# A change to a kernel

A Trainium2 kernel in Tile for eight cores. Each change is traced through the code before it is run; then its result is given, and at the end why.

## The inputs

From the reference program:

~~~python
kernel_name = 'mk_xattn_ffn_d2_seqx_r8_82fae3'
~~~

The reference program's inputs, by name, type and shape, before any split over the cores:

~~~text
x: bfloat16 [64, 128, 128]
ctx_1024: bfloat16 [64, 120, 128]
L0_xattn_W: bfloat16 [128, 128]
L0_xattn_b: bfloat16 [128]
L0_ffn_gate_w: bfloat16 [128, 8]
L0_ffn_sh_gate: bfloat16 [128, 256]
L0_ffn_sh_up: bfloat16 [128, 256]
L0_ffn_sh_down: bfloat16 [256, 128]
L0_ffn_rt_gate: bfloat16 [8, 128, 256]
L0_ffn_rt_up: bfloat16 [8, 128, 256]
L0_ffn_rt_down: bfloat16 [8, 256, 128]
L1_xattn_Wq: bfloat16 [128, 128]
L1_xattn_bq: bfloat16 [128]
L1_xattn_Wk: bfloat16 [128, 128]
L1_xattn_bk: bfloat16 [128]
L1_xattn_Wv: bfloat16 [128, 128]
L1_xattn_bv: bfloat16 [128]
L1_ffn_W_in: bfloat16 [2040, 128]
L1_ffn_b_in: bfloat16 [2040]
L1_ffn_W_out: bfloat16 [128, 2040]
~~~

## The kernel

This version passes the check below.

~~~python
import numpy as np
from concourse import mybir
from concourse.libnrt import PhysicalAddress, get_dma_mask_from_physical, logical_to_physical_core_id
N_GROUPS = 2
GT = 4
M = 120
BIG = 2.0**30
def input_shard_spec():
    s = (("core_a", "core_b", "hbm"), None, None)
    return {"x": s, "ctx_1024": s}
def _tree_tables():
    inner = np.zeros((128, 128), np.float32)
    leaf = np.zeros((128, 128), np.float32)
    for n in range(255):
        col = inner[:, n] if n < 127 else leaf[:, n - 127]
        k, rights = n, 0
        while k:
            up, right = (k - 1) // 2, (k - 1) % 2
            col[up] = BIG if right else -BIG
            rights += right
            k = up
        col[127] = -BIG * rights
    return inner, leaf
def kernel(tc, ins, outs):
    nc = tc.nc
    f32, bf16, fp16 = mybir.dt.float32, mybir.dt.bfloat16, mybir.dt.float16
    Act, Alu, AX = mybir.ActivationFunctionType, mybir.AluOpType, mybir.AxisListType
    out = outs[0]
    V, S, T, G = nc.vector, nc.scalar, nc.tensor, nc.gpsimd
    tree_i, tree_l = _tree_tables()
    sel = np.zeros((128, 8, 128), np.float32)
    for e in range(8):
        sel[e, e, :] = 1.0
    const = np.concatenate(
        [np.eye(128, dtype=np.float32), tree_i, tree_l, sel.reshape(128, 1024)], axis=1
    )
    const_dram = nc.inline_tensor(const.astype(mybir.dt.np(bf16)), name="consts")
    rank8 = np.tile(8.0 - np.arange(8, dtype=np.float32), (128, 4, 1))
    rank_dram = nc.inline_tensor(rank8.reshape(128, 32), name="rank8")
    import contextlib
    with contextlib.ExitStack() as stack:
        wp = stack.enter_context(tc.sbuf_pool(name="weights", bufs=1))
        sp = stack.enter_context(tc.sbuf_pool(name="work", bufs=2))
        pp = stack.enter_context(tc.psum_pool(name="psum", bufs=6))
        pa = stack.enter_context(tc.psum_pool(name="psum_acc", bufs=2))
        xin = wp.tile([128, 8, 128], bf16, name="xin")
        ctx = wp.tile([M, 8, 132], bf16, name="ctx")
        cst = wp.tile([128, 128 * 3 + 1024], bf16, name="cst")
        for g in range(2):
            b = slice(4 * g, 4 * g + 4)
            nc.sync.dma_start(out=xin[:, b, :], in_=ins["x"][b].rearrange("b t h -> t b h"))
        nc.scalar.dma_start(out=ctx[:, :, 0:128], in_=ins["ctx_1024"].rearrange("b m h -> m b h"))
        nc.sync.dma_start(out=cst[:], in_=const_dram[:, :])
        w0 = wp.tile([128, 128], bf16, name="w0")
        nc.scalar.dma_start(out=w0[:], in_=ins["L0_xattn_W"][:, :])
        vecs = wp.tile([128, 3], bf16, name="vecs")
        for i, k in enumerate(("L0_xattn_b", "L1_xattn_bq", "L1_xattn_bk")):
            nc.scalar.dma_start(out=vecs[:, i : i + 1], in_=ins[k].rearrange("(h o) -> h o", o=1))
        wqkv = wp.tile([128, 3, 128], bf16, name="wqkv")
        for i, k in enumerate(("L1_xattn_Wq", "L1_xattn_Wk", "L1_xattn_Wv")):
            nc.scalar.dma_start(out=wqkv[:, i, :], in_=ins[k][:, :])
        bv = wp.tile([128, 128], bf16, name="bv")
        nc.scalar.dma_start(out=bv[:], in_=ins["L1_xattn_bv"].rearrange("(o h) -> o h", o=1).broadcast_to([128, 128]))
        gw = wp.tile([128, 8], bf16, name="gw")
        nc.sync.dma_start(out=gw[:], in_=ins["L0_ffn_gate_w"][:, :])
        rank = wp.tile([128, 4, 8], f32, name="rank")
        nc.sync.dma_start(out=rank[:], in_=rank_dram[:, :].rearrange("p (a b) -> p a b", a=4))
        shg = wp.tile([128, 256], bf16, name="shg")
        shu = wp.tile([128, 256], bf16, name="shu")
        shd = wp.tile([128, 2, 128], bf16, name="shd")
        nc.sync.dma_start(out=shg[:], in_=ins["L0_ffn_sh_gate"][:, :])
        nc.sync.dma_start(out=shu[:], in_=ins["L0_ffn_sh_up"][:, :])
        nc.sync.dma_start(out=shd[:], in_=ins["L0_ffn_sh_down"].rearrange("(c i) h -> i c h", c=2))
        rtg = wp.tile([128, 8, 256], bf16, name="rtg")
        rtu = wp.tile([128, 8, 256], bf16, name="rtu")
        rtd = wp.tile([128, 16, 128], bf16, name="rtd")
        nc.sync.dma_start(out=rtg[:], in_=ins["L0_ffn_rt_gate"].rearrange("e h i -> h e i"))
        nc.sync.dma_start(out=rtu[:], in_=ins["L0_ffn_rt_up"].rearrange("e h i -> h e i"))
        nc.sync.dma_start(out=rtd[:], in_=ins["L0_ffn_rt_down"].rearrange("e (c i) h -> i (e c) h", c=2))
        win_i = wp.tile([128, 8, 128], bf16, name="win_i")
        win_l = wp.tile([128, 8, 128], bf16, name="win_l")
        wv = ins["L1_ffn_W_in"].rearrange("(p n) d -> n p d", p=8)
        nc.sync.dma_start(out=win_i[0:127], in_=wv[0:127])
        nc.sync.dma_start(out=win_l[:], in_=wv[127:255])
        wout = wp.tile([128, 2040], bf16, name="wout")
        nc.sync.dma_start(out=wout[:], in_=ins["L1_ffn_W_out"][:, :])
        bin8 = wp.tile([128, 256], bf16, name="bin8")
        V.memset(bin8[:], 0.0)
        nc.sync.dma_start(out=bin8[0:8, 0:255], in_=ins["L1_ffn_b_in"].rearrange("(p n) -> p n", p=8))
        ident = cst[:, 0:128]
        tri_i = cst[:, 128:256]
        tri_l = cst[:, 256:384]
        mhalf = wp.tile([128, GT], f32, name="mhalf")
        V.memset(mhalf[:], -0.5)
        idh = wp.tile([128, 128], fp16, name="idh")
        V.tensor_copy(out=idh[:], in_=ident)
        V.memset(ctx[:, :, 128:129], 1.0)
        def psum(dt=f32, n=512):
            return pp.tile([128, n], dt, name="ps")
        ctxT = wp.tile([128, 8 * M], bf16, name="ctxT")
        t = psum(bf16, 1024)
        for b in range(8):
            T.transpose(t[:, b * M : (b + 1) * M], ctx[:, b, 0:128], ident[0:M, 0:M])
        V.tensor_copy(out=ctxT[:], in_=t[:, 0 : 8 * M])
        b0rep = wp.tile([128, 128], bf16, name="b0rep")
        bqrep = wp.tile([128, 128], fp16, name="bqrep")
        V.tensor_copy(out=b0rep[:], in_=vecs[:, 0:1].broadcast_to([128, 128]))
        V.tensor_copy(out=bqrep[:], in_=vecs[:, 1:2].broadcast_to([128, 128]))
        bk32 = wp.tile([128, 1], f32, name="bk32")
        V.tensor_copy(out=bk32[:], in_=vecs[:, 2:3])
        cwT = wp.tile([128, 8 * M], fp16, name="cwT")
        for h in range(2):
            c = slice(480 * h, 480 * h + 480)
            t = psum()
            T.matmul(t[:, 0:480], w0[:], ctxT[:, c], start=True, stop=True)
            S.copy(out=cwT[:, c], in_=t[:, 0:480])
        scale = float(1.0 / np.sqrt(np.float32(128.0)))
        t = psum(bf16, 1024)
        T.transpose(t[:, 0:128], wqkv[:, 0, :], ident)
        wqT = wp.tile([128, 128], bf16, name="wqT")
        V.tensor_copy(out=wqT[:], in_=t[:, 0:128])
        kpT = wp.tile([128, 8 * M], fp16, name="kpT")
        mT = wp.tile([128, 8 * M], fp16, name="mT")
        for h in range(2):
            c = slice(480 * h, 480 * h + 480)
            t = psum()
            T.matmul(t[:, 0:480], wqkv[:, 1, :], ctxT[:, c], start=True, stop=True)
            V.tensor_scalar(out=kpT[:, c], in0=t[:, 0:480], scalar1=bk32[:], scalar2=scale, op0=Alu.add, op1=Alu.mult)
            t = psum()
            T.matmul(t[:, 0:480], wqT[:], kpT[:, c], start=True, stop=True)
            S.copy(out=mT[:, c], in_=t[:, 0:480])
        vp = wp.tile([M, 8, 132], fp16, name="vp")
        V.memset(vp[:, :, 128:129], 1.0)
        for h in range(2):
            t = psum()
            for j in range(4):
                b = 4 * h + j
                T.matmul(t[0:M, j * 128 : j * 128 + 128], ctxT[:, b * M : (b + 1) * M], wqkv[:, 2, :], start=True, stop=True)
            V.tensor_tensor(
                out=vp[:, 4 * h : 4 * h + 4, 0:128],
                in0=t[0:M, :].rearrange("p (a b) -> p a b", a=4),
                in1=bv[0:M, :].unsqueeze(1).broadcast_to([M, 4, 128]),
                op=Alu.add,
            )
        wiT = wp.tile([128, 8, 128], bf16, name="wiT")
        wlT = wp.tile([128, 8, 128], bf16, name="wlT")
        woTi = wp.tile([128, 8, 128], bf16, name="woTi")
        woTl = wp.tile([128, 8, 128], bf16, name="woTl")
        V.memset(wiT[:, :, 127:128], 0.0)
        G.memset(woTi[:], 0.0)
        thr = wp.tile([128, 8], f32, name="thr")
        bin_i = wp.tile([128, 8], f32, name="bin_i")
        bin_l = wp.tile([128, 8], f32, name="bin_l")
        def prep_tree():
            t = psum(bf16, 1024)
            for p in range(8):
                T.transpose(t[:, p * 128 : p * 128 + 127], win_i[0:127, p, :], ident[0:127, 0:127])
            V.tensor_copy(out=wiT[:, :, 0:127], in_=t[:].rearrange("p (a b) -> p a b", a=8)[:, :, 0:127])
            t = psum(bf16, 1024)
            for p in range(8):
                T.transpose(t[:, p * 128 : p * 128 + 128], win_l[:, p, :], ident)
            S.copy(out=wlT[:].rearrange("p a b -> p (a b)"), in_=t[:])
            t = psum(bf16, 1024)
            for p in range(8):
                T.transpose(t[0:127, p * 128 : p * 128 + 128], wout[:, p * 255 : p * 255 + 127], ident)
            V.tensor_copy(out=woTi[0:127].rearrange("p a b -> p (a b)"), in_=t[0:127])
            t = psum(bf16, 1024)
            for p in range(8):
                T.transpose(t[:, p * 128 : p * 128 + 128], wout[:, p * 255 + 127 : p * 255 + 255], ident)
            S.copy(out=woTl[:].rearrange("p a b -> p (a b)"), in_=t[:])
            t = psum(bf16, 1024)
            T.transpose(t[0:127, 0:128], bin8[:, 0:127], ident)
            T.transpose(t[:, 128:256], bin8[:, 127:255], ident)
            V.memset(thr[:], -1.0)
            V.memset(bin_i[:], 0.0)
            V.tensor_scalar(out=thr[0:127], in0=t[0:127, 0:8], scalar1=-1.0, scalar2=None, op0=Alu.mult)
            V.tensor_copy(out=bin_i[0:127], in_=t[0:127, 0:8])
            V.tensor_copy(out=bin_l[:], in_=t[:, 128:136])
        def layernorm(src):
            st = sp.tile([128, GT, 6], f32, name="st")
            mv = sp.tile([128, GT, 2], f32, name="mv")
            for j in range(GT):
                V.bn_stats(out=st[:, j, :], in_=src[j])
            for j in range(GT):
                V.bn_aggr(out=mv[:, j, :], in_=st[:, j, :])
            rs = sp.tile([128, GT], f32, name="rs")
            ve = sp.tile([128, GT], f32, name="ve")
            G.tensor_scalar_add(out=ve[:], in0=mv[:, :, 1], scalar1=1e-5)
            G.tensor_tensor(out=rs[:], in0=ve[:], in1=mhalf[:], op=Alu.pow)
            xn = sp.tile([128, GT, 128], fp16, name="xn")
            for j in range(GT):
                V.tensor_scalar(
                    out=xn[:, j, :], in0=src[j], scalar1=mv[:, j, 0:1], scalar2=rs[:, j : j + 1],
                    op0=Alu.subtract, op1=Alu.mult,
                )
            return xn
        def transposed(xn, name):
            t = psum(fp16, 512)
            for j in range(GT):
                T.transpose(t[:, j * 128 : j * 128 + 128], xn[:, j, :], idh[:])
            xT = sp.tile([128, 512], fp16, name=name)
            S.copy(out=xT[:], in_=t[:])
            return xT
        def attention(g, src, keyT, biasT, repl, vals, name):
            xn = layernorm(src)
            xT = transposed(xn, "xT")
            sc = psum()
            for j in range(GT):
                b = 4 * g + j
                o = sc[:, j * 128 : j * 128 + M]
                T.matmul(o, xT[:, j * 128 : j * 128 + 128], keyT[:, b * M : (b + 1) * M], start=True, stop=False)
                T.matmul(o, repl[:], biasT[:, b * M : (b + 1) * M], start=False, stop=True)
            sc3 = sc[:].rearrange("p (a b) -> p a b", a=GT)
            mx = sp.tile([128, GT], f32, name="mx")
            V.tensor_reduce(out=mx[:], in_=sc3[:, :, 0:M], axis=AX.X, op=Alu.max, negate=True)
            pr = sp.tile([128, GT, 128], fp16, name="pr")
            for j in range(GT):
                S.activation(out=pr[:, j, 0:M], in_=sc3[:, j, 0:M], func=Act.Exp, bias=mx[:, j : j + 1])
            t = psum(fp16, 512)
            for j in range(GT):
                T.transpose(t[0:M, j * 128 : j * 128 + 128], pr[:, j, 0:M], idh[:])
            pT = sp.tile([M, 512], fp16, name="pT")
            S.copy(out=pT[:], in_=t[0:M, :])
            res = sp.tile([128, GT, 128], f32, name=name)
            ri = sp.tile([128, GT], f32, name="ri")
            for h in range(2):
                o = psum()
                for k in range(2):
                    j = 2 * h + k
                    T.matmul(o[:, k * 256 : k * 256 + 129], pT[:, j * 128 : j * 128 + 128], vals[:, 4 * g + j, 0:129], start=True, stop=True)
                o3 = o[:].rearrange("p (a b) -> p a b", a=2)
                V.reciprocal(out=ri[:, 2 * h : 2 * h + 2], in_=o3[:, :, 128])
                for k in range(2):
                    j = 2 * h + k
                    V.scalar_tensor_tensor(
                        out=res[:, j, :], in0=o3[:, k, 0:128], scalar=ri[:, j : j + 1], in1=src[j],
                        op0=Alu.mult, op1=Alu.add,
                    )
            return res
        def glu(gp, up, name):
            th = sp.tile([128, 512], fp16, name="th")
            S.activation(out=th[:], in_=gp[:], func=Act.Tanh, scale=0.5)
            a = sp.tile([128, 512], f32, name="ga")
            V.scalar_tensor_tensor(out=a[:], in0=th[:], scalar=1.0, in1=gp[:], op0=Alu.add, op1=Alu.mult)
            r = sp.tile([128, 512], bf16, name=name)
            V.scalar_tensor_tensor(out=r[:], in0=a[:], scalar=0.5, in1=up[:], op0=Alu.mult, op1=Alu.mult)
            return r
        def moe(g, x):
            xn = layernorm([x[:, j, :] for j in range(GT)])
            xT = transposed(xn, "xT")
            lg = psum()
            for j in range(GT):
                T.matmul(lg[:, 8 * j : 8 * j + 8], xT[:, j * 128 : j * 128 + 128], gw[:], start=True, stop=True)
            l3 = lg[:, 0:32].rearrange("p (a b) -> p a b", a=GT)
            top = sp.tile([128, GT], f32, name="top")
            V.tensor_reduce(out=top[:], in_=l3, axis=AX.X, op=Alu.max)
            eq = sp.tile([128, GT, 8], f32, name="eq")
            V.tensor_tensor(out=eq[:], in0=l3, in1=top[:].unsqueeze(2).broadcast_to([128, GT, 8]), op=Alu.is_ge)
            V.tensor_tensor(out=eq[:], in0=eq[:], in1=rank[:], op=Alu.mult)
            first = sp.tile([128, GT], f32, name="first")
            V.tensor_reduce(out=first[:], in_=eq[:], axis=AX.X, op=Alu.max)
            hot = sp.tile([128, GT, 128], bf16, name="hot")
            G.memset(hot[:], 0.0)
            V.tensor_tensor(out=hot[:, :, 0:8], in0=eq[:], in1=first[:].unsqueeze(2).broadcast_to([128, GT, 8]), op=Alu.is_equal)
            sg = sp.tile([128, GT], f32, name="sg")
            S.activation(out=sg[:], in_=top[:], func=Act.Tanh, scale=0.5)
            V.tensor_scalar(out=sg[:], in0=sg[:], scalar1=0.5, scalar2=0.5, op0=Alu.mult, op1=Alu.add)
            xs = sp.tile([128, GT, 128], fp16, name="xs")
            for j in range(GT):
                V.tensor_scalar(out=xs[:, j, :], in0=xn[:, j, :], scalar1=sg[:, j : j + 1], scalar2=None, op0=Alu.mult)
            xsT = transposed(xs, "xsT")
            t = psum(bf16, 1024)
            for j in range(GT):
                T.transpose(t[:, j * 128 : j * 128 + 128], hot[:, j, :], ident)
            hotT = sp.tile([128, 512], bf16, name="hotT")
            S.copy(out=hotT[:], in_=t[:, 0:512])
            mk = sp.tile([128, 8, 512], bf16, name="mk")
            xe = sp.tile([128, 8, 512], fp16, name="xe")
            for e in range(8):
                t = psum()
                T.matmul(t[:], cst[:, 384 + e * 128 : 512 + e * 128], hotT[:], start=True, stop=True)
                S.copy(out=mk[:, e, :], in_=t[:])
                V.tensor_tensor(out=xe[:, e, :], in0=xsT[:], in1=mk[:, e, :], op=Alu.mult)
            acc = pa.tile([128, 512], f32, name="acc")
            def down(a, w, first, last):
                for j in range(GT):
                    T.matmul(
                        acc[:, j * 128 : j * 128 + 128], a[:, j * 128 : j * 128 + 128], w,
                        start=first and j == 0, stop=last, skip_group_check=True,
                    )
            for c in range(2):
                gp, up = psum(), psum()
                cs = slice(128 * c, 128 * c + 128)
                T.matmul(gp[:], shg[:, cs], xT[:], start=True, stop=True)
                T.matmul(up[:], shu[:, cs], xT[:], start=True, stop=True)
                a = glu(gp, up, "act")
                down(a, shd[:, c, :], c == 0, False)
            for c in range(2):
                gp, up = psum(), psum()
                cs = slice(128 * c, 128 * c + 128)
                for e in range(8):
                    T.matmul(gp[:], rtg[:, e, cs], xe[:, e, :], start=e == 0, stop=e == 7)
                for e in range(8):
                    T.matmul(up[:], rtu[:, e, cs], xe[:, e, :], start=e == 0, stop=e == 7)
                a = glu(gp, up, "act")
                for e in range(8):
                    ae = sp.tile([128, 512], bf16, name="ae")
                    V.tensor_tensor(out=ae[:], in0=a[:], in1=mk[:, e, :], op=Alu.mult)
                    down(ae, rtd[:, 2 * e + c, :], False, c == 1 and e == 7)
            res = sp.tile([128, GT, 128], f32, name="x2")
            V.tensor_tensor(out=res[:].rearrange("p a b -> p (a b)"), in0=acc[:], in1=x[:].rearrange("p a b -> p (a b)"), op=Alu.add)
            return res
        def tree(g, x, dst):
            xn = layernorm([x[:, j, :] for j in range(GT)])
            xT = transposed(xn, "xT")
            acc = pa.tile([128, 512], f32, name="acc")
            for p in range(8):
                li, ll = psum(), psum()
                T.matmul(li[:], wiT[:, p, :], xT[:], start=True, stop=False, skip_group_check=True)
                T.matmul(ll[:], wlT[:, p, :], xT[:], start=True, stop=False)
                dec = sp.tile([128, 512], bf16, name="dec")
                V.tensor_scalar(out=dec[:], in0=li[:], scalar1=thr[:, p : p + 1], scalar2=None, op0=Alu.is_gt)
                T.matmul(li[:], tri_i, dec[:], start=False, stop=True, skip_group_check=True)
                T.matmul(ll[:], tri_l, dec[:], start=False, stop=True)
                ai = sp.tile([128, 512], bf16, name="ai")
                al = sp.tile([128, 512], bf16, name="al")
                S.activation(out=ai[:], in_=li[:], func=Act.Silu, bias=bin_i[:, p : p + 1])
                S.activation(out=al[:], in_=ll[:], func=Act.Silu, bias=bin_l[:, p : p + 1])
                for q, (a, w) in enumerate(((ai, woTi), (al, woTl))):
                    for j in range(GT):
                        T.matmul(
                            acc[:, j * 128 : j * 128 + 128], a[:, j * 128 : j * 128 + 128], w[:, p, :],
                            start=p == 0 and q == 0 and j == 0, stop=p == 7 and q == 1, skip_group_check=True,
                        )
            V.tensor_tensor(out=dst.rearrange("p a b -> p (a b)"), in0=acc[:], in1=x[:].rearrange("p a b -> p (a b)"), op=Alu.add)
        mine = [wp.tile([128, 4, 128], bf16, name=f"mine{g}") for g in range(2)]
        every = [wp.tile([128, 8, 512], bf16, name=f"every{g}") for g in range(2)]
        ov = out.rearrange("(r g b) t h -> g r t b h", r=8, g=2)
        def to_rank0(cc, g):
            ET = mybir.EngineType
            for arm in tc.SwitchCoreId([ET.Pool, ET.SP], n=256):
                rank = arm.logical % 8
                base = arm.logical - rank
                phys = [logical_to_physical_core_id(base + r, arm.node_id_4, trn_type="TRN2") for r in range(8)]
                masks = [get_dma_mask_from_physical(phys[r], phys[0]) for r in range(8)]
                if rank == 0:
                    nc.sync.dma_start(out=ov[g, 0], in_=mine[g][:])
                    cc.wait_entry_barrier(synchronizes=[every[g][:]])
                    cc.wait_inc(cc.sems[g], sum(m.bit_count() for m in masks[1:]), acquire=[every[g][:]])
                    for r in range(1, 8):
                        nc.sync.dma_start(out=ov[g, r], in_=every[g][:, r, :].rearrange("p (b h) -> p b h", b=4))
                else:
                    pa = PhysicalAddress.from_phys(phys[0], node_id=arm.node_id_4)
                    cc.remote_dma(
                        every[g][:, rank, :], mine[g][:].rearrange("p b h -> p (b h)"), remote_sem=cc.sems[g],
                        pid=pa.pnc, routing_id=pa.rid, dma_engine_mask=masks[rank],
                    )
        x1 = [attention(g, [xin[:, 4 * g + j, :] for j in range(GT)], cwT, ctxT, b0rep, ctx, "x1") for g in range(2)]
        x2 = [moe(g, x1[g]) for g in range(2)]
        prep_tree()
        x3 = [attention(g, [x2[g][:, j, :] for j in range(GT)], mT, kpT, bqrep, vp, "x3") for g in range(2)]
        with tc.collective(replica_groups=[list(range(8))], shared_outs=[e[:] for e in every], sems=2) as cc:
            for g in range(2):
                tree(g, x3[g], mine[g][:])
                to_rank0(cc, g)
~~~

## The check

Each version is built for the chip and then run in the instruction-level simulator with its race detector on. The run must end, and the outputs must be finite and agree with the reference within bounds. A version can fail by a data race, a semaphore race, a deadlock, NaN or inf, wrong values, a read of memory that it has not written, or a refusal by the build. The simulator fills memory that was never written with NaN and refuses most reads of bytes that still belong to an earlier tile. Tile gives a tile its slot at its first write; tiles of one tag take their slots in the order in which the code first writes them, while other ready work may be reordered; a deadlock over slots is found when the kernel is built. The race detector takes semaphore waits and drains, with what follows from them, as order. Queue order serves between TensorE's matmuls and transposes, except in the row-tile case below; on another engine it does not order a compute instruction's write after an earlier compute instruction's read, whatever the distance. It also counts as data races, when nothing orders them, two engines on one PSUM bank and 32-partition quadrant, reads included; two matmuls from different row tiles of one tiling mode into one bank and quadrant; and two Pool instructions in which different Q7 cores both read or both write the same 16 partitions, the cores being counted from each operand's start partition. A wait on an engine's compute instruction covers its earlier compute instructions. Most reads of SBUF or PSUM bytes last written under another tensor's name are refused, padding included.

## Change 1, to the kernel above

~~~diff
--- before.py
+++ after.py
@@ -28,13 +28,15 @@
     out = outs[0]
     V, S, T, G = nc.vector, nc.scalar, nc.tensor, nc.gpsimd
     tree_i, tree_l = _tree_tables()
-    sel = np.zeros((128, 8, 128), np.float32)
+    sel = np.zeros((8, 8, 128), np.float32)
     for e in range(8):
         sel[e, e, :] = 1.0
-    const = np.concatenate(
-        [np.eye(128, dtype=np.float32), tree_i, tree_l, sel.reshape(128, 1024)], axis=1
-    )
-    const_dram = nc.inline_tensor(const.astype(mybir.dt.np(bf16)), name="consts")
+    np_bf, np_h = mybir.dt.np(bf16), mybir.dt.np(fp16)
+    eye = np.eye(128, dtype=np.float32)
+    ident_dram = nc.inline_tensor(eye.astype(np_bf), name="ident")
+    identh_dram = nc.inline_tensor(eye.astype(np_h), name="identh")
+    tri_dram = nc.inline_tensor(np.concatenate([tree_i, tree_l], axis=1).astype(np_bf), name="tri")
+    sel_dram = nc.inline_tensor(sel.reshape(8, 1024).astype(np_bf), name="sel")
     rank8 = np.tile(8.0 - np.arange(8, dtype=np.float32), (128, 4, 1))
     rank_dram = nc.inline_tensor(rank8.reshape(128, 32), name="rank8")
     import contextlib
@@ -43,101 +45,113 @@
         sp = stack.enter_context(tc.sbuf_pool(name="work", bufs=2))
         pp = stack.enter_context(tc.psum_pool(name="psum", bufs=6))
         pa = stack.enter_context(tc.psum_pool(name="psum_acc", bufs=2))
-        xin = wp.tile([128, 8, 128], bf16, name="xin")
-        ctx = wp.tile([M, 8, 132], bf16, name="ctx")
-        cst = wp.tile([128, 128 * 3 + 1024], bf16, name="cst")
-        for g in range(2):
-            b = slice(4 * g, 4 * g + 4)
-            nc.sync.dma_start(out=xin[:, b, :], in_=ins["x"][b].rearrange("b t h -> t b h"))
-        nc.scalar.dma_start(out=ctx[:, :, 0:128], in_=ins["ctx_1024"].rearrange("b m h -> m b h"))
-        nc.sync.dma_start(out=cst[:], in_=const_dram[:, :])
+        xin = [wp.tile([128, GT, 128], bf16, name=f"xin{g}") for g in range(2)]
+        ctx = [wp.tile([M, GT, 132], bf16, name=f"ctx{g}") for g in range(2)]
+        ident = wp.tile([128, 128], bf16, name="ident")
+        idh = wp.tile([128, 128], fp16, name="idh")
         w0 = wp.tile([128, 128], bf16, name="w0")
-        nc.scalar.dma_start(out=w0[:], in_=ins["L0_xattn_W"][:, :])
         vecs = wp.tile([128, 3], bf16, name="vecs")
-        for i, k in enumerate(("L0_xattn_b", "L1_xattn_bq", "L1_xattn_bk")):
-            nc.scalar.dma_start(out=vecs[:, i : i + 1], in_=ins[k].rearrange("(h o) -> h o", o=1))
         wqkv = wp.tile([128, 3, 128], bf16, name="wqkv")
-        for i, k in enumerate(("L1_xattn_Wq", "L1_xattn_Wk", "L1_xattn_Wv")):
-            nc.scalar.dma_start(out=wqkv[:, i, :], in_=ins[k][:, :])
         bv = wp.tile([128, 128], bf16, name="bv")
-        nc.scalar.dma_start(out=bv[:], in_=ins["L1_xattn_bv"].rearrange("(o h) -> o h", o=1).broadcast_to([128, 128]))
         gw = wp.tile([128, 8], bf16, name="gw")
-        nc.sync.dma_start(out=gw[:], in_=ins["L0_ffn_gate_w"][:, :])
+        sel_t = wp.tile([8, 1024], bf16, name="sel_t")
+        tri = wp.tile([128, 256], bf16, name="tri")
         rank = wp.tile([128, 4, 8], f32, name="rank")
-        nc.sync.dma_start(out=rank[:], in_=rank_dram[:, :].rearrange("p (a b) -> p a b", a=4))
         shg = wp.tile([128, 256], bf16, name="shg")
         shu = wp.tile([128, 256], bf16, name="shu")
         shd = wp.tile([128, 2, 128], bf16, name="shd")
-        nc.sync.dma_start(out=shg[:], in_=ins["L0_ffn_sh_gate"][:, :])
-        nc.sync.dma_start(out=shu[:], in_=ins["L0_ffn_sh_up"][:, :])
-        nc.sync.dma_start(out=shd[:], in_=ins["L0_ffn_sh_down"].rearrange("(c i) h -> i c h", c=2))
         rtg = wp.tile([128, 8, 256], bf16, name="rtg")
         rtu = wp.tile([128, 8, 256], bf16, name="rtu")
         rtd = wp.tile([128, 16, 128], bf16, name="rtd")
-        nc.sync.dma_start(out=rtg[:], in_=ins["L0_ffn_rt_gate"].rearrange("e h i -> h e i"))
-        nc.sync.dma_start(out=rtu[:], in_=ins["L0_ffn_rt_up"].rearrange("e h i -> h e i"))
-        nc.sync.dma_start(out=rtd[:], in_=ins["L0_ffn_rt_down"].rearrange("e (c i) h -> i (e c) h", c=2))
         win_i = wp.tile([128, 8, 128], bf16, name="win_i")
         win_l = wp.tile([128, 8, 128], bf16, name="win_l")
+        wout = wp.tile([128, 2040], bf16, name="wout")
+        bin8 = wp.tile([128, 256], bf16, name="bin8")
+        G.memset(bin8[:], 0.0)
+        def load(q, dst, src):
+            q.dma_start(out=dst, in_=src)
+        def load_x(q, g):
+            src = ins["x"][4 * g : 4 * g + 4].rearrange("(q c) (k s) h -> (c k) q (s h)", c=2, s=2)
+            load(q, xin[g][:].rearrange("p (q s) h -> p q (s h)", s=2), src)
+        def load_ctx(q, g):
+            load(q, ctx[g][:, :, 0:128], ins["ctx_1024"][4 * g : 4 * g + 4].rearrange("b m h -> m b h"))
+        Q = nc.sync
+        load_x(Q, 0)
+        load_ctx(S, 0)
+        load(Q, ident[:], ident_dram[:, :])
+        load(S, w0[:], ins["L0_xattn_W"][:, :])
+        load(Q, idh[:], identh_dram[:, :])
+        load(Q, vecs[:, 0:1], ins["L0_xattn_b"].rearrange("(h o) -> h o", o=1))
+        load_x(Q, 1)
+        load_ctx(Q, 1)
+        load(Q, gw[:], ins["L0_ffn_gate_w"][:, :])
+        load(Q, rank[:], rank_dram[:, :].rearrange("p (a b) -> p a b", a=4))
+        load(Q, sel_t[:], sel_dram[:, :])
+        load(Q, shg[:], ins["L0_ffn_sh_gate"][:, :])
+        load(Q, shu[:], ins["L0_ffn_sh_up"][:, :])
+        load(Q, rtg[:], ins["L0_ffn_rt_gate"].rearrange("e h i -> h e i"))
+        load(Q, rtu[:], ins["L0_ffn_rt_up"].rearrange("e h i -> h e i"))
+        load(Q, shd[:], ins["L0_ffn_sh_down"].rearrange("(c i) h -> i c h", c=2))
+        load(Q, rtd[:], ins["L0_ffn_rt_down"].rearrange("e (c i) h -> i (e c) h", c=2))
+        for i, k in enumerate(("L1_xattn_bq", "L1_xattn_bk")):
+            load(Q, vecs[:, i + 1 : i + 2], ins[k].rearrange("(h o) -> h o", o=1))
+        for i, k in enumerate(("L1_xattn_Wq", "L1_xattn_Wk", "L1_xattn_Wv")):
+            load(Q, wqkv[:, i, :], ins[k][:, :])
+        load(Q, bv[:], ins["L1_xattn_bv"].rearrange("(o h) -> o h", o=1).broadcast_to([128, 128]))
         wv = ins["L1_ffn_W_in"].rearrange("(p n) d -> n p d", p=8)
-        nc.sync.dma_start(out=win_i[0:127], in_=wv[0:127])
-        nc.sync.dma_start(out=win_l[:], in_=wv[127:255])
-        wout = wp.tile([128, 2040], bf16, name="wout")
-        nc.sync.dma_start(out=wout[:], in_=ins["L1_ffn_W_out"][:, :])
-        bin8 = wp.tile([128, 256], bf16, name="bin8")
-        V.memset(bin8[:], 0.0)
-        nc.sync.dma_start(out=bin8[0:8, 0:255], in_=ins["L1_ffn_b_in"].rearrange("(p n) -> p n", p=8))
-        ident = cst[:, 0:128]
-        tri_i = cst[:, 128:256]
-        tri_l = cst[:, 256:384]
+        load(Q, win_i[0:127], wv[0:127])
+        load(Q, win_l[:], wv[127:255])
+        load(Q, wout[:], ins["L1_ffn_W_out"][:, :])
+        load(Q, bin8[0:8, 0:255], ins["L1_ffn_b_in"].rearrange("(p n) -> p n", p=8))
+        load(Q, tri[:], tri_dram[:, :])
+        tri_i = tri[:, 0:128]
+        tri_l = tri[:, 128:256]
         mhalf = wp.tile([128, GT], f32, name="mhalf")
-        V.memset(mhalf[:], -0.5)
-        idh = wp.tile([128, 128], fp16, name="idh")
-        V.tensor_copy(out=idh[:], in_=ident)
-        V.memset(ctx[:, :, 128:129], 1.0)
+        G.memset(mhalf[:], -0.5)
+        for g in range(2):
+            G.memset(ctx[g][:, :, 128:129], 1.0)
         def psum(dt=f32, n=512):
             return pp.tile([128, n], dt, name="ps")
-        ctxT = wp.tile([128, 8 * M], bf16, name="ctxT")
-        t = psum(bf16, 1024)
-        for b in range(8):
-            T.transpose(t[:, b * M : (b + 1) * M], ctx[:, b, 0:128], ident[0:M, 0:M])
-        V.tensor_copy(out=ctxT[:], in_=t[:, 0 : 8 * M])
+        ctxT = [wp.tile([128, 4 * M], bf16, name=f"ctxT{g}") for g in range(2)]
+        cwT = [wp.tile([128, 4 * M], fp16, name=f"cwT{g}") for g in range(2)]
         b0rep = wp.tile([128, 128], bf16, name="b0rep")
         bqrep = wp.tile([128, 128], fp16, name="bqrep")
-        V.tensor_copy(out=b0rep[:], in_=vecs[:, 0:1].broadcast_to([128, 128]))
-        V.tensor_copy(out=bqrep[:], in_=vecs[:, 1:2].broadcast_to([128, 128]))
         bk32 = wp.tile([128, 1], f32, name="bk32")
-        V.tensor_copy(out=bk32[:], in_=vecs[:, 2:3])
-        cwT = wp.tile([128, 8 * M], fp16, name="cwT")
-        for h in range(2):
-            c = slice(480 * h, 480 * h + 480)
+        wqT = wp.tile([128, 128], bf16, name="wqT")
+        kpT = [wp.tile([128, 4 * M], fp16, name=f"kpT{g}") for g in range(2)]
+        mT = [wp.tile([128, 4 * M], fp16, name=f"mT{g}") for g in range(2)]
+        vp = [wp.tile([M, 4, 132], fp16, name=f"vp{g}") for g in range(2)]
+        for g in range(2):
+            G.memset(vp[g][:, :, 128:129], 1.0)
+        def prep_l0(g):
+            t = psum(bf16, 1024)
+            for b in range(4):
+                T.transpose(t[:, b * M : (b + 1) * M], ctx[g][:, b, 0:128], ident[0:M, 0:M])
+            S.copy(out=ctxT[g][:], in_=t[:, 0 : 4 * M])
+            if g == 0:
+                V.tensor_copy(out=b0rep[:], in_=vecs[:, 0:1].broadcast_to([128, 128]))
             t = psum()
-            T.matmul(t[:, 0:480], w0[:], ctxT[:, c], start=True, stop=True)
-            S.copy(out=cwT[:, c], in_=t[:, 0:480])
+            T.matmul(t[:, 0 : 4 * M], w0[:], ctxT[g][:], start=True, stop=True)
+            S.copy(out=cwT[g][:], in_=t[:, 0 : 4 * M])
         scale = float(1.0 / np.sqrt(np.float32(128.0)))
-        t = psum(bf16, 1024)
-        T.transpose(t[:, 0:128], wqkv[:, 0, :], ident)
-        wqT = wp.tile([128, 128], bf16, name="wqT")
-        V.tensor_copy(out=wqT[:], in_=t[:, 0:128])
-        kpT = wp.tile([128, 8 * M], fp16, name="kpT")
-        mT = wp.tile([128, 8 * M], fp16, name="mT")
-        for h in range(2):
-            c = slice(480 * h, 480 * h + 480)
+        def prep_l1(g):
+            if g == 0:
+                V.tensor_copy(out=bqrep[:], in_=vecs[:, 1:2].broadcast_to([128, 128]))
+                V.tensor_copy(out=bk32[:], in_=vecs[:, 2:3])
+                t = psum(bf16, 1024)
+                T.transpose(t[:, 0:128], wqkv[:, 0, :], ident[:])
+                S.copy(out=wqT[:], in_=t[:, 0:128])
             t = psum()
-            T.matmul(t[:, 0:480], wqkv[:, 1, :], ctxT[:, c], start=True, stop=True)
-            V.tensor_scalar(out=kpT[:, c], in0=t[:, 0:480], scalar1=bk32[:], scalar2=scale, op0=Alu.add, op1=Alu.mult)
+            T.matmul(t[:, 0 : 4 * M], wqkv[:, 1, :], ctxT[g][:], start=True, stop=True)
+            V.tensor_scalar(out=kpT[g][:], in0=t[:, 0 : 4 * M], scalar1=bk32[:], scalar2=scale, op0=Alu.add, op1=Alu.mult)
             t = psum()
-            T.matmul(t[:, 0:480], wqT[:], kpT[:, c], start=True, stop=True)
-            S.copy(out=mT[:, c], in_=t[:, 0:480])
-        vp = wp.tile([M, 8, 132], fp16, name="vp")
-        V.memset(vp[:, :, 128:129], 1.0)
-        for h in range(2):
+            T.matmul(t[:, 0 : 4 * M], wqT[:], kpT[g][:], start=True, stop=True)
+            S.copy(out=mT[g][:], in_=t[:, 0 : 4 * M])
             t = psum()
             for j in range(4):
-                b = 4 * h + j
-                T.matmul(t[0:M, j * 128 : j * 128 + 128], ctxT[:, b * M : (b + 1) * M], wqkv[:, 2, :], start=True, stop=True)
+                T.matmul(t[0:M, j * 128 : j * 128 + 128], ctxT[g][:, j * M : (j + 1) * M], wqkv[:, 2, :], start=True, stop=True)
             V.tensor_tensor(
-                out=vp[:, 4 * h : 4 * h + 4, 0:128],
+                out=vp[g][:, :, 0:128],
                 in0=t[0:M, :].rearrange("p (a b) -> p a b", a=4),
                 in1=bv[0:M, :].unsqueeze(1).broadcast_to([M, 4, 128]),
                 op=Alu.add,
@@ -158,19 +172,19 @@
             V.tensor_copy(out=wiT[:, :, 0:127], in_=t[:].rearrange("p (a b) -> p a b", a=8)[:, :, 0:127])
             t = psum(bf16, 1024)
             for p in range(8):
-                T.transpose(t[:, p * 128 : p * 128 + 128], win_l[:, p, :], ident)
+                T.transpose(t[:, p * 128 : p * 128 + 128], win_l[:, p, :], ident[:])
             S.copy(out=wlT[:].rearrange("p a b -> p (a b)"), in_=t[:])
             t = psum(bf16, 1024)
             for p in range(8):
-                T.transpose(t[0:127, p * 128 : p * 128 + 128], wout[:, p * 255 : p * 255 + 127], ident)
+                T.transpose(t[0:127, p * 128 : p * 128 + 128], wout[:, p * 255 : p * 255 + 127], ident[:])
             V.tensor_copy(out=woTi[0:127].rearrange("p a b -> p (a b)"), in_=t[0:127])
             t = psum(bf16, 1024)
             for p in range(8):
-                T.transpose(t[:, p * 128 : p * 128 + 128], wout[:, p * 255 + 127 : p * 255 + 255], ident)
+                T.transpose(t[:, p * 128 : p * 128 + 128], wout[:, p * 255 + 127 : p * 255 + 255], ident[:])
             S.copy(out=woTl[:].rearrange("p a b -> p (a b)"), in_=t[:])
             t = psum(bf16, 1024)
-            T.transpose(t[0:127, 0:128], bin8[:, 0:127], ident)
-            T.transpose(t[:, 128:256], bin8[:, 127:255], ident)
+            T.transpose(t[0:127, 0:128], bin8[:, 0:127], ident[:])
+            T.transpose(t[:, 128:256], bin8[:, 127:255], ident[:])
             V.memset(thr[:], -1.0)
             V.memset(bin_i[:], 0.0)
             V.tensor_scalar(out=thr[0:127], in0=t[0:127, 0:8], scalar1=-1.0, scalar2=None, op0=Alu.mult)
@@ -185,7 +199,7 @@
                 V.bn_aggr(out=mv[:, j, :], in_=st[:, j, :])
             rs = sp.tile([128, GT], f32, name="rs")
             ve = sp.tile([128, GT], f32, name="ve")
-            G.tensor_scalar_add(out=ve[:], in0=mv[:, :, 1], scalar1=1e-5)
+            V.tensor_scalar_add(out=ve[:], in0=mv[:, :, 1], scalar1=1e-5)
             G.tensor_tensor(out=rs[:], in0=ve[:], in1=mhalf[:], op=Alu.pow)
             xn = sp.tile([128, GT, 128], fp16, name="xn")
             for j in range(GT):
@@ -204,12 +218,12 @@
         def attention(g, src, keyT, biasT, repl, vals, name):
             xn = layernorm(src)
             xT = transposed(xn, "xT")
+            xv = xT[:].rearrange("p (q s c k) -> p q c s k", q=2, s=2, c=2)
             sc = psum()
             for j in range(GT):
-                b = 4 * g + j
                 o = sc[:, j * 128 : j * 128 + M]
-                T.matmul(o, xT[:, j * 128 : j * 128 + 128], keyT[:, b * M : (b + 1) * M], start=True, stop=False)
-                T.matmul(o, repl[:], biasT[:, b * M : (b + 1) * M], start=False, stop=True)
+                T.matmul(o, xv[:, j // 2, j % 2], keyT[g][:, j * M : (j + 1) * M], start=True, stop=False)
+                T.matmul(o, repl[:], biasT[g][:, j * M : (j + 1) * M], start=False, stop=True)
             sc3 = sc[:].rearrange("p (a b) -> p a b", a=GT)
             mx = sp.tile([128, GT], f32, name="mx")
             V.tensor_reduce(out=mx[:], in_=sc3[:, :, 0:M], axis=AX.X, op=Alu.max, negate=True)
@@ -226,8 +240,12 @@
             for h in range(2):
                 o = psum()
                 for k in range(2):
-                    j = 2 * h + k
-                    T.matmul(o[:, k * 256 : k * 256 + 129], pT[:, j * 128 : j * 128 + 128], vals[:, 4 * g + j, 0:129], start=True, stop=True)
+                    for c in range(2):
+                        j = 2 * h + c
+                        T.matmul(
+                            o[64 * c : 64 * c + 64, k * 256 : k * 256 + 129],
+                            pT[:, j * 128 + k * 64 : j * 128 + k * 64 + 64], vals[g][:, j, 0:129], start=True, stop=True,
+                        )
                 o3 = o[:].rearrange("p (a b) -> p a b", a=2)
                 V.reciprocal(out=ri[:, 2 * h : 2 * h + 2], in_=o3[:, :, 128])
                 for k in range(2):
@@ -259,9 +277,8 @@
             V.tensor_tensor(out=eq[:], in0=eq[:], in1=rank[:], op=Alu.mult)
             first = sp.tile([128, GT], f32, name="first")
             V.tensor_reduce(out=first[:], in_=eq[:], axis=AX.X, op=Alu.max)
-            hot = sp.tile([128, GT, 128], bf16, name="hot")
-            G.memset(hot[:], 0.0)
-            V.tensor_tensor(out=hot[:, :, 0:8], in0=eq[:], in1=first[:].unsqueeze(2).broadcast_to([128, GT, 8]), op=Alu.is_equal)
+            hot = sp.tile([128, GT, 8], bf16, name="hot")
+            V.tensor_tensor(out=hot[:], in0=eq[:], in1=first[:].unsqueeze(2).broadcast_to([128, GT, 8]), op=Alu.is_equal)
             sg = sp.tile([128, GT], f32, name="sg")
             S.activation(out=sg[:], in_=top[:], func=Act.Tanh, scale=0.5)
             V.tensor_scalar(out=sg[:], in0=sg[:], scalar1=0.5, scalar2=0.5, op0=Alu.mult, op1=Alu.add)
@@ -271,16 +288,16 @@
             xsT = transposed(xs, "xsT")
             t = psum(bf16, 1024)
             for j in range(GT):
-                T.transpose(t[:, j * 128 : j * 128 + 128], hot[:, j, :], ident)
-            hotT = sp.tile([128, 512], bf16, name="hotT")
-            S.copy(out=hotT[:], in_=t[:, 0:512])
+                T.transpose(t[0:8, j * 128 : j * 128 + 128], hot[:, j, :], ident[:])
+            hotT = sp.tile([8, 512], bf16, name="hotT")
+            S.copy(out=hotT[:], in_=t[0:8, 0:512])
             mk = sp.tile([128, 8, 512], bf16, name="mk")
             xe = sp.tile([128, 8, 512], fp16, name="xe")
             for e in range(8):
                 t = psum()
-                T.matmul(t[:], cst[:, 384 + e * 128 : 512 + e * 128], hotT[:], start=True, stop=True)
+                T.matmul(t[:], sel_t[:, e * 128 : e * 128 + 128], hotT[:], start=True, stop=True)
                 S.copy(out=mk[:, e, :], in_=t[:])
-                V.tensor_tensor(out=xe[:, e, :], in0=xsT[:], in1=mk[:, e, :], op=Alu.mult)
+                (G if e % 4 == 3 else V).tensor_tensor(out=xe[:, e, :], in0=xsT[:], in1=mk[:, e, :], op=Alu.mult)
             acc = pa.tile([128, 512], f32, name="acc")
             def down(a, w, first, last):
                 for j in range(GT):
@@ -305,7 +322,7 @@
                 a = glu(gp, up, "act")
                 for e in range(8):
                     ae = sp.tile([128, 512], bf16, name="ae")
-                    V.tensor_tensor(out=ae[:], in0=a[:], in1=mk[:, e, :], op=Alu.mult)
+                    (G if e % 4 == 3 else V).tensor_tensor(out=ae[:], in0=a[:], in1=mk[:, e, :], op=Alu.mult)
                     down(ae, rtd[:, 2 * e + c, :], False, c == 1 and e == 7)
             res = sp.tile([128, GT, 128], f32, name="x2")
             V.tensor_tensor(out=res[:].rearrange("p a b -> p (a b)"), in0=acc[:], in1=x[:].rearrange("p a b -> p (a b)"), op=Alu.add)
@@ -335,7 +352,7 @@
             V.tensor_tensor(out=dst.rearrange("p a b -> p (a b)"), in0=acc[:], in1=x[:].rearrange("p a b -> p (a b)"), op=Alu.add)
         mine = [wp.tile([128, 4, 128], bf16, name=f"mine{g}") for g in range(2)]
         every = [wp.tile([128, 8, 512], bf16, name=f"every{g}") for g in range(2)]
-        ov = out.rearrange("(r g b) t h -> g r t b h", r=8, g=2)
+        ov = out.rearrange("(r g q c) (k s) h -> g r (c k) q (s h)", r=8, g=2, q=2, s=2)
         def to_rank0(cc, g):
             ET = mybir.EngineType
             for arm in tc.SwitchCoreId([ET.Pool, ET.SP], n=256):
@@ -344,21 +361,33 @@
                 phys = [logical_to_physical_core_id(base + r, arm.node_id_4, trn_type="TRN2") for r in range(8)]
                 masks = [get_dma_mask_from_physical(phys[r], phys[0]) for r in range(8)]
                 if rank == 0:
-                    nc.sync.dma_start(out=ov[g, 0], in_=mine[g][:])
+                    nc.sync.dma_start(out=ov[g, 0], in_=mine[g][:].rearrange("p (q s) h -> p q (s h)", q=2))
                     cc.wait_entry_barrier(synchronizes=[every[g][:]])
                     cc.wait_inc(cc.sems[g], sum(m.bit_count() for m in masks[1:]), acquire=[every[g][:]])
                     for r in range(1, 8):
-                        nc.sync.dma_start(out=ov[g, r], in_=every[g][:, r, :].rearrange("p (b h) -> p b h", b=4))
+                        nc.sync.dma_start(out=ov[g, r], in_=every[g][:, r, :].rearrange("p (q n) -> p q n", q=2))
                 else:
                     pa = PhysicalAddress.from_phys(phys[0], node_id=arm.node_id_4)
                     cc.remote_dma(
                         every[g][:, rank, :], mine[g][:].rearrange("p b h -> p (b h)"), remote_sem=cc.sems[g],
                         pid=pa.pnc, routing_id=pa.rid, dma_engine_mask=masks[rank],
                     )
-        x1 = [attention(g, [xin[:, 4 * g + j, :] for j in range(GT)], cwT, ctxT, b0rep, ctx, "x1") for g in range(2)]
-        x2 = [moe(g, x1[g]) for g in range(2)]
+        def att0(g):
+            return attention(g, [xin[g][:, j, :] for j in range(GT)], cwT, ctxT, b0rep, ctx, "x1")
+        def att1(g, x):
+            return attention(g, [x[:, j, :] for j in range(GT)], mT, kpT, bqrep, vp, "x3")
+        x1, x2, x3 = [None] * 2, [None] * 2, [None] * 2
+        prep_l0(0)
+        x1[0] = att0(0)
+        prep_l0(1)
+        x1[1] = att0(1)
+        x2[0] = moe(0, x1[0])
+        prep_l1(0)
+        x3[0] = att1(0, x2[0])
+        prep_l1(1)
+        x2[1] = moe(1, x1[1])
         prep_tree()
-        x3 = [attention(g, [x2[g][:, j, :] for j in range(GT)], mT, kpT, bqrep, vp, "x3") for g in range(2)]
+        x3[1] = att1(1, x2[1])
         with tc.collective(replica_groups=[list(range(8))], shared_outs=[e[:] for e in every], sems=2) as cc:
             for g in range(2):
                 tree(g, x3[g], mine[g][:])
~~~

### Trace

**Step 1. The hunks in order.**
- Constants: `sel` shrinks to 8 rows. `consts` is split into inline tensors `ident`, `identh`, `tri` and `sel`.
- Loads: `xin` and `ctx` become one tile per group. `load_x` permutes tokens. Most loads go to the sync queue. The memsets of `bin8`, `mhalf` and the ones columns move to Pool.
- `ctxT`, `cwT`, `kpT`, `mT` and `vp` become lists per group, filled by `prep_l0` and `prep_l1`.
- `prep_tree`: `ident` becomes `ident[:]`.
- layernorm: `ve` moves from Pool to VectorE.
- attention: the strided view `xv`, and the value product as four matmuls on partition halves.
- moe: `hot` has 8 columns, `hotT` 8 partitions, the selector matmul K=8. Every fourth product goes to Pool.
- Output: `ov` is permuted, with matching views of `mine` and `every`.
- Order of calls: group 0 runs through L1 attention before `moe(1, ...)`.

**Step 2. What layout does `load_x` give?** The source is `"(q c) (k s) h -> (c k) q (s h)"` on 4 batches of [128, 128]. The strides are q 32768, c 16384, k 256, s 128, h 1. The merge (c k) needs 16384 = 64·256, which holds. The merge (s h) needs 128 = 128·1, which also holds. The destination `xin[g]` viewed `p (q s) h -> p q (s h)` is [128, 2, 256], the same shape. So partition p = 64c+k, slot j = 2q+s holds batch 2q+c, token 2k+s. Dim 0 alone carries the partition on the SBUF side, as the Trainium skill's SBUF page requires.

**Step 3. Do the scores pick one batch each?** `transposed` gives columns 128·slot + p, in the order (q s c k). `xv` is `p q c s k`, and `xv[:, j // 2, j % 2]` is [128, 2, 64] with s step 128 and k step 1.
- j=0: q=0, c=0, columns 0..63 and 128..191, batch 0.
- j=1: columns 64..127 and 192..255, batch 1.
- j=3: q=1, c=1, columns 320..383 and 448..511, batch 3.

Each gives 128 stationary columns, ordered 64s+k. The moving operand is `keyT[g][:, j * M : ...]`, the context of batch j. The output row is 64s+k. The bias matmul uses replicated columns, so row order does not matter to it. A stationary operand with two free dims fits the start-plus-step encoding; whether the builder insists on two dims is not in the printed lines.

**Step 4. Does the value product undo that order?** `pT` column 128j + 64s + k belongs to batch j. The loop variable `k` plays s, and j = 2h+c.
- h=0, k=0, c=0: `o[0:64, 0:129]` from `pT[:, 0:64]`, batch 0, s=0.
- h=0, k=0, c=1: `o[64:128, 0:129]` from `pT[:, 128:192]`, batch 1, s=0.
- h=0, k=1, c=0: `o[0:64, 256:385]` from `pT[:, 64:128]`.
- h=1, k=1, c=1: `o[64:128, 256:385]` from `pT[:, 448:512]`, batch 3, s=1.

The result row is 64c+k, section s, with q=h. The reader takes `o3[:, k, 0:128]` with slot 2h+k = 2q+s and adds `src[j]` of that slot. The order matches Step 2. The inner `for c` leaves j at 2h+1, but the next loop sets `j = 2 * h + k` again.

**Step 5. Are these four matmuls legal in one bank?** Highest byte: 385·4 = 1540, below 2048. The output starts at partition 0 or 64, a legal column tile. K is 120 from partition 0, so all share one row tile. `start=True` with k=1, c=0 clears bits over quadrants 0 and 1 of the bank, where the k=0 group is already finished; bits are cleared, not data. Nothing accumulates later. The reciprocal reads column 128 of both sections on 128 partitions, all written by the four. No row-tile conflict arises.

**Step 6. Does the 8-row selector read unwritten memory?** `hot` is [128, 4, 8], written whole by `is_equal`. The transpose writes `t[0:8, j * 128 : ...]`, j=0..3, columns 0..511. The copy reads `t[0:8, 0:512]` into `hotT[8, 512]`. The matmul contracts 8 rows: `sel_t[:, e * 128 : ...]` has ones only in row e, so e=0 broadcasts row 0, e=4 row 4 and e=7 row 7. A K=8 matmul may sit in a smaller row tile. Does it share a bank unordered with a K=128 one? Each `ps` tile is emptied by `S.copy(out=mk[:, e, :] ...)` before its slot is reused, and the wait on that copy separates the two.

**Step 7. Pool operands.** For e=3 and 7, Pool reads `xsT`, `mk` or `a`, and writes `xe` or `ae`. All are in SBUF; none is in PSUM. All start at partition 0, so core k always has partitions 16k..16k+15, as do the memsets on 120 and 128 partitions. `ae` has two slots: e=3 reuses the slot of e=1 and waits for its `down`, and e=4 waits for e=2's. Cross-engine waits come from the framework. The rounding dtypes are unchanged. `ve` on VectorE reads `mv` and feeds Pool's `pow`; `mhalf` is written by Pool.

**Step 8. Does the late Pool product break the order in `acc`?** The only `start` is the shared product's first matmul, j=0. Routed matmuls add onto the same column blocks as their predecessors, so each block keeps its order by write-after-write. A late `ae` at e=3 delays the chain rather than changing bits.

**Step 9. Who writes each new name first?** `ident`, `idh`, `tri`, `sel_t`: one DMA each. `vecs` columns 0, 1 and 2 are all loaded before `prep_l0` or `prep_l1` in the code. `ctx[g]` columns 0..127 come from DMA and column 128 from Pool; 0:129 is read. `ctxT[g]`: 4·120 = 480 columns copied, 480 read. `vp[g]`: 0..127 by the add, 128 by memset. `bin8` is cleared on 128 partitions, then its DMA overlaps and is ordered. The inline tensors `ident` and `tri` share names with tiles; pool tiles repeat names throughout this kernel, so a refusal is unlikely, but the printed lines do not settle it.

**Step 10. Slots with the new order.** `x1`: two tiles, two slots. `x2` and `x3` likewise. `moe(1, x1[1])` comes after `x3[0]`, and no third tile of those tags exists. `acc` runs moe0, moe1, tree0, tree1 over two slots, each freed by its final add. At most two `ps` tiles are held together, against six. No cycle appears. `cst` took 2816 B; `ident` 256, `tri` 512 and `sel_t` 2048 give 2816 too, since `idh` existed already.

**Step 11. The output permutation.** moe and tree act per token, so layout persists. `ov` takes batch 8r+4g+2q+c, token 2k+s to partition 64c+k, section q, element (s h). `mine[g]` is (q s) h, so `p q (s h)` agrees. `every[g][:, r, :]` split with q=2 gives n=256 in (s h) order. Rank 1, g=1, q=1, c=1 is batch 15, the last of its shard. Semaphore counts and the entry barrier are unchanged.

**Step 12. Weighing.** No fault emerged. The riskiest new access is the half-partition write `o[64 * c : 64 * c + 64, ...]` with its permuted `pT` slice; it is closed by `in0=o3[:, k, 0:128]` with `j = 2 * h + k`, which restores load order. What remains is builder acceptance of the strided stationary view, the merged rearranges and the shared names. The forecast is a pass.

Verdict before the run: it passes the check (chance of passing: 85 in 100).

### Result

The version was refused by the build.

~~~text
AssertionError: matmul: the stationary operand (lhsT) lowers to [[512, 128], [128, 2], [1, 64]], which must be a [K, M] pattern with exactly one free dimension (got 3 dims including the partition dim); slice or rearrange lhsT so its free dims merge (the compiler back end: "RHS AP can only have one free dimension")
~~~

## Trying a fix

The message lists [step, count] pairs of lhsT: [512, 128] is the partition dim of `xT`, [128, 2] is s and [1, 64] is k. They come from `xv[:, j // 2, j % 2]`, set off by the new `xv` line. Slots are 2q+s and partitions 64c+k, so `xT` columns run (q s c k); one batch fixes q and c and leaves two 64-column runs 128 apart, which cannot merge. Step 3 left this builder limit open. A repair must make every batch's 128 columns contiguous, in order 64s+k, before the matmul. The evacuation of the transposes is the place: it can write order (q c s k), keeping the loads and scores. Only `attention` may ask for it, since `moe` and `tree` need slot order. The value product's `pT` slices are 64 contiguous columns, so they need no change.

~~~diff
--- before.py
+++ after.py
@@ -209,19 +209,26 @@
                 )
             return xn
-        def transposed(xn, name):
+        def transposed(xn, name, by_batch=False):
             t = psum(fp16, 512)
             for j in range(GT):
                 T.transpose(t[:, j * 128 : j * 128 + 128], xn[:, j, :], idh[:])
             xT = sp.tile([128, 512], fp16, name=name)
-            S.copy(out=xT[:], in_=t[:])
+            if by_batch:
+                for q in range(2):
+                    cols = slice(256 * q, 256 * q + 256)
+                    S.copy(
+                        out=xT[:, cols].rearrange("p (c s k) -> p s c k", c=2, s=2),
+                        in_=t[:, cols].rearrange("p (s c k) -> p s c k", s=2, c=2),
+                    )
+            else:
+                S.copy(out=xT[:], in_=t[:])
             return xT
         def attention(g, src, keyT, biasT, repl, vals, name):
             xn = layernorm(src)
-            xT = transposed(xn, "xT")
-            xv = xT[:].rearrange("p (q s c k) -> p q c s k", q=2, s=2, c=2)
+            xT = transposed(xn, "xT", by_batch=True)
             sc = psum()
             for j in range(GT):
                 o = sc[:, j * 128 : j * 128 + M]
-                T.matmul(o, xv[:, j // 2, j % 2], keyT[g][:, j * M : (j + 1) * M], start=True, stop=False)
+                T.matmul(o, xT[:, j * 128 : j * 128 + 128], keyT[g][:, j * M : (j + 1) * M], start=True, stop=False)
                 T.matmul(o, repl[:], biasT[g][:, j * M : (j + 1) * M], start=False, stop=True)
             sc3 = sc[:].rearrange("p (a b) -> p a b", a=GT)
~~~

Each score matmul now takes 128 contiguous columns, one free dimension. For j = 2q+c they hold s = 0 then s = 1 of batch j, the order that the `pT` slices expect. The two copies write all 512 columns. The new risk is an output pattern with three free dims on ScalarE; no tile or space is added. A second fault behind the refused build, in the half-partition writes or the permuted DMAs, remains possible but appears unlikely. Chance of passing: 85 in 100.

The patched version passed the check.

The run confirms that the build accepts the contiguous slices and that the values hold with both ScalarE copies; the patched version was not run on a chip. The patch cures the fault and keeps the change apart from the strided view `xv`, which it drops. Its price is two evacuation copies per `attention` call instead of one. The code shows another place: splitting each score product into one matmul per 64-column run, untested. That would also give one free dimension, so "must make every batch's 128 columns contiguous" was too strong. Hunks such as the Pool products passed only together with the rest.

## Why change 1 failed

The message gives the rule that decides the case: in a plain matmul (no DoubleRow), a stationary operand must be a `[K, M]` pattern with exactly one free dimension, so several free dims serve only where they merge into one. Before the change the score matmul took `xT[:, j * 128 : j * 128 + 128]`, since each slot held one whole batch and its columns were a single contiguous run. The refusal turns on the operand's pattern and not on its element count.

On a chip. The build refuses this version, so no program exists and nothing reaches a chip.

The trace in hindsight. Step 3 reached the faulty line and derived the very shape, "[128, 2, 64] with s step 128 and k step 1". It then treated the 128 columns as enough, said the operand "fits the start-plus-step encoding", and left the builder's view open. The general encoding of an operand does not show what the build accepts as a stationary operand. Comparing the old operand with the new one would have shown the change in kind: one free dim became two. Every other stationary operand in the changed kernel has one free dim. Step 12 named the stationary view only among leftovers and ranked the half-partition write of Step 5 as riskier.

Step 9 argued from repeated pool tile names, which says nothing about an inline tensor and a tile both called `ident` or `tri`. The patched version keeps those names and passes, and that is what settles the point. The column arithmetic of Steps 3 and 4 stands on recount.

To carry over. When a change feeds a rearranged view to a matmul as its stationary operand, write out its step and count pairs and check that the free dims merge into one. If they do not, the build refuses it, outside the DoubleRow modes, even when the element count is right.
